# A change to a kernel

A Trainium2 kernel in Tile for eight cores. Each change is traced through the code before it is run; then its result is given, and at the end why.

## The inputs

From the reference program:

~~~python
kernel_name = 'mk_xattn_seq_d1_seqx_r2_543892'
~~~

The reference program's inputs, by name, type and shape, before any split over the cores:

~~~text
x: bfloat16 [2, 1024, 640]
ctx_768: bfloat16 [2, 2048, 384]
L0_xattn_Wq: bfloat16 [640, 640]
L0_xattn_Wk: bfloat16 [384, 640]
L0_xattn_Wv: bfloat16 [384, 640]
L0_xattn_Wq_ca: bfloat16 [4, 640]
L0_xattn_Wk_ca: bfloat16 [384, 640]
L0_xattn_Wv_ca: bfloat16 [384, 640]
L0_xattn_Wout: bfloat16 [640, 640]
L0_xattn_b_out: bfloat16 [640]
~~~

## The kernel

This version passes the check below.

~~~python
from contextlib import ExitStack
import ml_dtypes
import numpy as np
from concourse import bass, mybir
from concourse.libnrt import (
    PhysicalAddress,
    get_dma_mask_from_physical,
    logical_to_physical_core_id,
)
BF = mybir.dt.bfloat16
F32 = mybir.dt.float32
AF = mybir.ActivationFunctionType
ALU = mybir.AluOpType
AX = mybir.AxisListType
POOL = mybir.EngineType.Pool
SHIFT = 48.0
U = 99
NK = 2044
ISC = 80.0 ** -0.5
def input_shard_spec():
    return {
        "x": ("core_a", None, None),
        "ctx_768": ("core_a", None, None),
        "L0_xattn_Wk": (None, ("core_b", "hbm")),
        "L0_xattn_Wv": (None, ("core_b", "hbm")),
    }
def _consts():
    hd = np.arange(640)
    m = (hd[:, None] // 80 == np.arange(8)[None, :]).astype(np.float32)
    mask_hd = m.reshape(5, 128, 8).transpose(1, 0, 2).reshape(128, 40)
    p = np.arange(128)
    mask_g = ((p[:, None] % 32) // 4 == np.arange(8)[None, :]).astype(np.float32)
    rep = np.zeros((128, 128), np.float32)
    rep[:4] = p[None, :] % 4 == np.arange(4)[:, None]
    ident = np.eye(128, dtype=np.float32)
    cst = np.concatenate([ident, rep, mask_hd, mask_g], axis=1).astype(ml_dtypes.bfloat16)
    idx = np.linspace(0, 383, 1024).astype(np.int64)
    e = np.zeros((4, U, 256), np.float32)
    for j in range(4):
        for r in range(256):
            e[j, idx[256 * j + r] - 95 * j, r] = 1.0
    return cst, e.astype(ml_dtypes.bfloat16)
def _peer(arm, rank):
    chip = arm.logical - arm.logical % 8
    phys = logical_to_physical_core_id(chip + rank, arm.node_id_4)
    pa = PhysicalAddress.from_phys(phys, node_id=arm.node_id_4)
    mask = get_dma_mask_from_physical(int(arm) % 128, phys)
    return pa, mask
CH = ((0, 128), (128, 64), (192, 32), (224, 32))
OFF = (0, 0, 0, 32)
NC = len(CH)
def kernel(tc, ins, outs):
    nc = tc.nc
    out = outs[0]
    x = ins["x"][0]
    ctx = ins["ctx_768"][0]
    Wq, Wk, Wv = ins["L0_xattn_Wq"], ins["L0_xattn_Wk"], ins["L0_xattn_Wv"]
    Wqca, Wkca, Wvca = ins["L0_xattn_Wq_ca"], ins["L0_xattn_Wk_ca"], ins["L0_xattn_Wv_ca"]
    Wout, bout = ins["L0_xattn_Wout"], ins["L0_xattn_b_out"]
    cst_np, e_np = _consts()
    cst_d = nc.inline_tensor(cst_np, name="cst_tab")
    e_d = nc.inline_tensor(e_np, name="e_tab")
    groups = [list(range(8))]
    ENG = {
        mybir.EngineType.PE, mybir.EngineType.Activation, mybir.EngineType.DVE,
        mybir.EngineType.SP, mybir.EngineType.Pool,
    }
    with (
        tc.tile_pool(name="w", bufs=1) as wp,
        tc.tile_pool(name="pt", bufs=4) as ptp,
        tc.tile_pool(name="tmp", bufs=2) as tp,
        tc.tile_pool(name="ps", bufs=2, space=bass.MemoryType.PSUM) as ps,
        tc.tile_pool(name="po", bufs=2, space=bass.MemoryType.PSUM) as po,
        tc.tile_pool(name="pm", bufs=2, space=bass.MemoryType.PSUM) as pm,
        tc.manual_schedule(engines=ENG),
    ):
        def w(name, shape, dt=BF):
            return wp.tile(shape, dt, name=name)
        cst = w("cst", [128, 304])
        ident = cst[:, 0:128]
        rep = cst[0:4, 128:256]
        mhd = cst[:, 256:296].rearrange("p (k h) -> p k h", h=8)
        mg = cst[:, 296:304]
        wqca = w("wqca", [4, 640])
        wql = w("wql", [128, 5, 160])
        wkv = w("wkv", [128, 3, 2, 160])
        wqf = w("wqf", [128, 5, 640])
        wkca = w("wkca", [128, 3, 640])
        wvca = w("wvca", [128, 3, 640])
        wo = w("wo", [128, 5, 640])
        xT = w("xT", [128, 5, 1024])
        cT = w("cT", [128, 3, 2048])
        xa = w("xa", [128, 8, 8, 81])
        ca4 = w("ca4", [4, U])
        esel = w("esel", [U, 256])
        KVn = w("KVn", [128, 2, 16, 2, 128])
        QT = w("QT", [80, 2, 4, 256])
        KT = w("KT", [128, 16, 2, 128])
        P1 = w("P1", [128, 8, 800 + 32])
        warm = w("warm", [128, 512])
        def stile():
            return ps.tile([128, 2, 512], F32, name="s")
        def otile():
            return po.tile([128, 512], F32, name="o")
        def mtile():
            return pm.tile([128, 512], F32, name="m")
        flip = [0]
        def stt():
            flip[0] ^= 1
            return otile() if flip[0] else mtile()
        kq = lambda t: t.rearrange("(k p) n -> p k n", p=128)
        Vt = lambda kt, h, kk: KVn[:kk, 1, kt, h, 0:81]
        nc.vector.memset(warm[:], 0.0)
        jP = nc.gpsimd.partition_id() % 4
        nc.gpsimd.dma_start(out=ca4[:], in_=ctx[NK:NK + 4, bass.ds(jP * 95, U)])
        nc.gpsimd.dma_start(out=cst[:], in_=cst_d[:, :])
        nc.gpsimd.dma_start(out=wqca[:], in_=Wqca[:, :])
        jA = nc.scalar.partition_id() % 4
        nc.scalar.dma_start(out=wql[:], in_=kq(Wq[:, :])[:, :, bass.ds(jA * 160, 160)])
        for i in range(4):
            nc.sync.dma_start_transpose(out=xT[:, :, i * 256:(i + 1) * 256], in_=x[i * 256:(i + 1) * 256, :])
        def ld_ctx(eng, i):
            eng.dma_start_transpose(out=cT[:, :, i * 512:(i + 1) * 512], in_=ctx[i * 512:(i + 1) * 512, :])
        nc.scalar.dma_start(out=wkv[:, :, 0, :], in_=kq(Wk[:, :]))
        nc.scalar.dma_start(out=wkv[:, :, 1, :], in_=kq(Wv[:, :]))
        for i in range(4):
            ld_ctx(nc.sync, i)
        nc.vector.memset(KVn[:, 1, :, :, 80:81], 1.0)
        nc.gpsimd.memset(KVn[:, 0, 4:16, :, 80:128], 0.0)
        nc.gpsimd.memset(P1[:, :, 792:832], 0.0)
        nc.gpsimd.memset(xa[:, :, :, 80:81], 1.0)
        outr0 = w("outr0", [128, 8, 640])
        outrb = w("outrb", [128, 8, 640])
        outr = [outr0[:], outrb[0:64], outrb[64:96], outrb[96:128]]
        for q in (outr0, outrb):
            nc.gpsimd.memset(q[:].rearrange("p r n -> p (r n)").bitcast(F32), 0.0)
        mw = mtile()
        for i in range(9):
            nc.tensor.matmul(mw[:], lhsT=warm[:, 0:128], rhs=warm[:], start=True, stop=True)
        def q_piece(i):
            m = stt()
            for h in range(2):
                for k in range(5):
                    nc.tensor.matmul(
                        m[:80, h * 256:h * 256 + 256], lhsT=wql[:, k, h * 80:h * 80 + 80],
                        rhs=xT[:, k, i * 256:(i + 1) * 256], start=k == 0, stop=k == 4,
                    )
            nc.vector.tensor_copy(
                out=QT[:, :, i, :], in_=m[:80, :].rearrange("p (h q) -> p h q", h=2)
            )
        q_piece(0)
        q_piece(1)
        wbd = w("wbd", [128, 5, 8, 4])
        t0 = pm.tile([128, 5, 4], BF, name="m")
        for k in range(5):
            nc.tensor.transpose(t0[:, k, :], wqca[:, k * 128:(k + 1) * 128], ident[0:4, 0:4])
        nc.vector.tensor_tensor(
            wbd[:], t0[:].unsqueeze(2).broadcast_to([128, 5, 8, 4]),
            mhd.unsqueeze(3).broadcast_to([128, 5, 8, 4]), op=ALU.mult,
        )
        cab = w("cab", [128, 8, U])
        m = mtile()
        nc.tensor.matmul(m[:, 0:U], lhsT=rep, rhs=ca4[:], start=True, stop=True)
        nc.vector.tensor_tensor(
            cab[:], m[:, 0:U].unsqueeze(1).broadcast_to([128, 8, U]),
            mg.unsqueeze(2).broadcast_to([128, 8, U]), op=ALU.mult,
        )
        q_piece(2)
        q_piece(3)
        G = w("G", [128, 256])
        m = mtile()
        for k in range(5):
            for i in range(4):
                nc.tensor.matmul(
                    m[32 * i:32 * i + 32, 0:256], lhsT=wbd[:, k, :, :].rearrange("p h t -> p (h t)"),
                    rhs=xT[:, k, i * 256:(i + 1) * 256], start=k == 0, stop=k == 4,
                    tile_position=(0, 32 * i),
                )
        nc.vector.tensor_copy(out=G[:], in_=m[:, 0:256])
        def b_scores(sub, n):
            st = [stile() for _ in range(2)]
            for i in range(4):
                nc.tensor.matmul(
                    st[i // 2][:, i % 2, 0:4 * U], lhsT=G[32 * i:32 * i + 32, sub * 128:sub * 128 + 128],
                    rhs=cab[32 * i:32 * i + 32, 4 * n:4 * n + 4, :].rearrange("p h u -> p (h u)"),
                    start=True, stop=True, tile_position=(32 * i, 0),
                )
            for g in range(2):
                nc.scalar.activation(
                    out=P1[:, 4 * g:4 * g + 4, :].rearrange("p (i s) f -> p i s f", s=2)[
                        :, :, sub, 4 * n * U:4 * n * U + 4 * U],
                    in_=st[g][:, :, 0:4 * U], func=AF.Exp, scale=ISC,
                )
        def k_direct(h):
            m = stt()
            for k in range(3):
                nc.tensor.matmul(
                    m[:80, :], lhsT=wkv[:, k, 0, h * 80:h * 80 + 80], rhs=cT[:, k, 0:512],
                    start=k == 0, stop=k == 2,
                )
            nc.vector.tensor_copy(out=KT[:80, 0:4, h, :], in_=m[:80, :].rearrange("p (k q) -> p k q", k=4))
        def v_pair(kt):
            m = stt()
            for i in range(2):
                for k in range(3):
                    nc.tensor.matmul(
                        m[:, i * 160:i * 160 + 160], lhsT=cT[:, k, (kt + i) * 128:(kt + i + 1) * 128],
                        rhs=wkv[:, k, 1, :], start=k == 0, stop=k == 2,
                    )
            nc.vector.tensor_copy(
                out=KVn[:, 1, kt:kt + 2, :, 0:80], in_=m[:, 0:320].rearrange("p (k h d) -> p k h d", k=2, h=2)
            )
        def kv_tile(kt):
            m = stt() if kt < 12 else mtile()
            for k in range(3):
                nc.tensor.matmul(
                    m[:, 0:320], lhsT=cT[:, k, kt * 128:(kt + 1) * 128],
                    rhs=wkv[:, k, :, :].rearrange("p a n -> p (a n)"), start=k == 0, stop=k == 2,
                )
            nc.vector.tensor_copy(
                out=KVn[:, :, kt, :, 0:80], in_=m[:, 0:320].rearrange("p (a h d) -> p a h d", a=2, h=2)
            )
        def kt_tr(n):
            nc.sync.dma_start_transpose(
                out=KT[:, 4 * n:4 * n + 4, :, :].rearrange("p k h q -> p (k h) q"),
                in_=KVn[:, 0, 4 * n:4 * n + 4, :, :].rearrange("p k h d -> p (k h d)"),
            )
        b_scores(0, 0)
        k_direct(0)
        k_direct(1)
        b_scores(0, 1)
        v_pair(0)
        v_pair(2)
        b_scores(1, 0)
        for kt in range(4, 8):
            kv_tile(kt)
        kt_tr(1)
        b_scores(1, 1)
        for kt in range(8, 12):
            kv_tile(kt)
        kt_tr(2)
        car = w("car", [128, 3, 8, 4])
        nc.gpsimd.tensor_copy(out=car[:], in_=cT[:, :, NK:NK + 4].unsqueeze(2).broadcast_to([128, 3, 8, 4]))
        xn = w("xn", [128, 8, 640])
        for g in range(2):
            nc.gpsimd.dma_start(
                out=xn[:, 4 * g:4 * g + 4, :],
                in_=x[g * 512:(g + 1) * 512, :].rearrange("(k p) n -> p k n", p=128),
            )
        for g in range(8):
            nc.gpsimd.tensor_copy(out=xa[:, g, :, 0:80], in_=xn[:, g, :].rearrange("p (h d) -> p h d", d=80))
        nc.gpsimd.dma_start(out=esel[:], in_=e_d[bass.ds(jP, 1), :, :].rearrange("a u r -> (a u) r"))
        xb0 = w("xb0", [128, 640], F32)
        xb1 = w("xb1", [128, 2, 320], F32)
        xo0 = w("xo0", [128, 640])
        xo1 = w("xo1", [128, 2, 320])
        br0 = w("br0", [128, 640])
        br1 = w("br1", [128, 320])
        brow = bout[:].rearrange("(o n) -> o n", o=1)
        nc.gpsimd.dma_start(out=xo0[:], in_=x[bass.ds(jP * 256, 128), :])
        nc.gpsimd.dma_start(out=br0[:], in_=brow.broadcast_to([128, 640]))
        for n in range(2):
            nc.gpsimd.dma_start(
                out=xo1[64 * n:64 * n + 64, :, :],
                in_=x[bass.ds(jP * 256 + 128, 128), n * 320:n * 320 + 320].rearrange("(c p) n -> p c n", p=64),
            )
            nc.gpsimd.dma_start(
                out=br1[64 * n:64 * n + 64, :], in_=brow[:, n * 320:n * 320 + 320].broadcast_to([64, 320])
            )
        nc.gpsimd.tensor_tensor(xb0[:], xo0[:], br0[:], op=ALU.add)
        nc.gpsimd.tensor_tensor(xb1[:], xo1[:], br1[:].unsqueeze(1).broadcast_to([128, 2, 320]), op=ALU.add)
        v2bd = w("v2bd", [32, 8, 80])
        p2e = w("p2e", [32, 256])
        c1 = w("c1", [128, 8, 80])
        r1 = w("r1", [128, 8, 1], F32)
        c1T = w("c1T", [128, 5, U])
        q2T = w("q2T", [128, 5, U])
        k2bd = w("k2bd", [128, 5, 8, 4])
        fill = []
        def b_av(n):
            o = mtile()
            o4 = o[:, 0:324].rearrange("p (h d) -> p h d", d=81)
            for h in range(4):
                def one(h=h):
                    for kt in range(8):
                        hh = 4 * n + h
                        nc.tensor.matmul(
                            o4[:, h, :], lhsT=P1[:, kt, hh * U:hh * U + 128], rhs=xa[:, kt, hh, :],
                            start=kt == 0, stop=kt == 7,
                        )
                yield one
            def ev():
                nc.vector.reciprocal(r1[:U, 4 * n:4 * n + 4, :], o4[:U, :, 80:81])
                nc.vector.tensor_tensor(
                    c1[:U, 4 * n:4 * n + 4, :], o4[:U, :, 0:80],
                    r1[:U, 4 * n:4 * n + 4, :].broadcast_to([U, 4, 80]), op=ALU.mult,
                )
            ev()
        def b_late():
            yield from b_av(0)
            yield from b_av(1)
            def k2():
                o = mtile()
                o5 = o[:, 0:20].rearrange("p (m u) -> p m u", u=4)
                for m in range(5):
                    for k in range(3):
                        nc.tensor.matmul(
                            o5[:, m, :], lhsT=wkca[:, k, m * 128:(m + 1) * 128], rhs=cT[:, k, NK:NK + 4],
                            start=k == 0, stop=k == 2,
                        )
                nc.vector.tensor_tensor(
                    k2bd[:], o5.unsqueeze(2).broadcast_to([128, 5, 8, 4]),
                    mhd.unsqueeze(3).broadcast_to([128, 5, 8, 4]), op=ALU.mult,
                )
            yield k2
            def v2(n):
                o = mtile()
                for k in range(3):
                    nc.tensor.matmul(
                        o[:32, 0:320], lhsT=car[:, k, :, :].rearrange("p h t -> p (h t)"),
                        rhs=wvca[:, k, n * 320:(n + 1) * 320], start=k == 0, stop=k == 2,
                    )
                nc.vector.tensor_tensor(
                    v2bd[:, 4 * n:4 * n + 4, :], o[:32, 0:320].rearrange("p (h d) -> p h d", d=80),
                    mg[:32, 4 * n:4 * n + 4].unsqueeze(2).broadcast_to([32, 4, 80]), op=ALU.mult,
                )
            yield lambda: v2(0)
            yield lambda: v2(1)
            def tr():
                c1f = c1[:U].rearrange("p h d -> p (h d)")
                t1 = pm.tile([128, 5, 100], BF, name="m")
                for k in range(5):
                    nc.tensor.transpose(t1[:, k, 0:U], c1f[:, k * 128:(k + 1) * 128], ident[:U, :U])
                nc.vector.tensor_copy(out=c1T[:], in_=t1[:, :, 0:U])
            yield tr
            o = mtile()
            o5 = o[:, 0:5 * U].rearrange("p (m u) -> p m u", u=U)
            for m in range(5):
                def q2(m=m):
                    for k in range(5):
                        nc.tensor.matmul(
                            o5[:, m, :], lhsT=wqf[:, k, m * 128:(m + 1) * 128], rhs=c1T[:, k, :],
                            start=k == 0, stop=k == 4,
                        )
                yield q2
            nc.vector.tensor_copy(out=q2T[:], in_=o5)
            def sc2():
                o = mtile()
                for m in range(5):
                    nc.tensor.matmul(
                        o[:U, 0:32], lhsT=q2T[:, m, :], rhs=k2bd[:, m, :, :].rearrange("p h t -> p (h t)"),
                        start=m == 0, stop=m == 4,
                    )
                sc = o[:U, 0:32].rearrange("p (h t) -> p h t", t=4)
                mx = w("mx", [U, 8, 1], F32)
                nc.vector.reduce_max(mx[:], sc, axis=AX.X)
                d2 = w("d2", [U, 8, 4], F32)
                nc.vector.tensor_tensor(d2[:], sc, mx[:].broadcast_to([U, 8, 4]), op=ALU.subtract)
                nc.scalar.activation(out=d2[:], in_=d2[:], func=AF.Exp, scale=ISC)
                sm = w("sm", [U, 8, 1], F32)
                nc.vector.reduce_sum(sm[:], d2[:], axis=AX.X)
                nc.vector.reciprocal(sm[:], sm[:])
                p2 = w("p2", [U, 8, 4])
                nc.vector.tensor_tensor(p2[:], d2[:], sm[:].broadcast_to([U, 8, 4]), op=ALU.mult)
                return p2
            box = []
            yield lambda: box.append(sc2())
            def ex():
                o = mtile()
                nc.tensor.matmul(
                    o[:32, 0:256], lhsT=box[0][:].rearrange("p h t -> p (h t)"), rhs=esel[:], start=True, stop=True
                )
                nc.vector.tensor_copy(out=p2e[:], in_=o[:32, 0:256])
            yield ex
        ngrp = [nr * 4 // 128 for lo, nr in CH]
        hsn = [w(f"hsn{c}", [128, ngrp[c], 160]) for c in range(NC)]
        hsr = [w(f"hsr{c}", [CH[c][1], 4, 160]) for c in range(NC)]
        def send_hs(cc, c):
            nr = CH[c][1]
            g = 128 // nr
            for arm in tc.SwitchCoreId([POOL], n=256):
                r = arm.logical % 8
                b0, jj = r - r % 4, r % 4
                for d in range(4):
                    pa, mask = _peer(arm, b0 + d)
                    cc.remote_dma(
                        hsr[c][:, jj, :], hsn[c][nr * (d % g):nr * (d % g) + nr, d // g, :], remote_sem=cc.sems[c],
                        pid=pa.pnc, routing_id=pa.rid, dma_engine_mask=mask,
                    )
        def wait_hs(cc, c):
            for arm in tc.SwitchCoreId([POOL], n=256):
                r = arm.logical % 8
                tot = sum(bin(_peer(arm, r - r % 4 + q)[1]).count("1") for q in range(4))
                cc.wait_inc(cc.sems[c], tot, acquire=[hsr[c][:]])
        def send_res(cc, c, res):
            nr = CH[c][1]
            for arm in tc.SwitchCoreId([POOL], n=256):
                r = arm.logical % 8
                pa, mask = _peer(arm, 0)
                if c == 0:
                    parts = [(outr[c][:, r, :], res[:])]
                else:
                    parts = [
                        (outr[c][:, r, n * 320:n * 320 + 320], res[64 * n + OFF[c]:64 * n + OFF[c] + nr, :])
                        for n in range(2)
                    ]
                for dst, src in parts:
                    cc.remote_dma(
                        dst, src, remote_sem=cc.sems[NC + c],
                        pid=pa.pnc, routing_id=pa.rid, dma_engine_mask=mask,
                    )
        def store(cc, c):
            for arm in tc.SwitchCoreId([POOL], n=256):
                if arm.logical % 8 == 0:
                    tot = sum(bin(_peer(arm, q)[1]).count("1") for q in range(8)) * (1 if c == 0 else 2)
                    cc.wait_inc(cc.sems[NC + c], tot, acquire=[outr[c]])
            lo, nr = CH[c]
            ov = out[:, :, :].rearrange("b (d q) n -> q (b d) n", d=4)[lo:lo + nr]
            nst = 4 if c == 0 else 1
            for q in range(nst):
                k = 8 // nst
                nc.sync.dma_start(out=ov[:, q * k:q * k + k, :], in_=outr[c][:, q * k:q * k + k, :])
        def out_proj(cc, c):
            lo, nr = CH[c]
            hr = hsr[c][:].rearrange("p j n -> p (j n)")
            v2f = v2bd[:].rearrange("p h d -> p (h d)")
            hT = w(f"hT{c}", [128, 5, nr])
            res = w(f"res{c}", [128, 640 if c == 0 else 320])
            def trs(a, b):
                mt = mtile()
                for m in range(a, b):
                    oo = mt[:, (m - a) * nr:(m - a) * nr + nr]
                    nc.tensor.matmul(oo, lhsT=hr[:, m * 128:(m + 1) * 128], rhs=ident[:nr, :nr], start=True, stop=False)
                    nc.tensor.matmul(
                        oo, lhsT=v2f[:, m * 128:(m + 1) * 128], rhs=p2e[:, lo:lo + nr], start=False, stop=True,
                    )
                nc.vector.tensor_copy(
                    out=hT[:, a:b, :].rearrange("p m q -> p (m q)"), in_=mt[:, 0:(b - a) * nr]
                )
            if c == 0:
                yield lambda: trs(0, 4)
                yield lambda: trs(4, 5)
                for n in range(2):
                    def mm(n=n):
                        mt = mtile()
                        for k in range(5):
                            nc.tensor.matmul(
                                mt[:, 0:320], lhsT=hT[:, k, :], rhs=wo[:, k, n * 320:(n + 1) * 320],
                                start=k == 0, stop=k == 4,
                            )
                        nc.vector.tensor_tensor(
                            res[:, n * 320:(n + 1) * 320], mt[:, 0:320], xb0[:, n * 320:(n + 1) * 320], op=ALU.add
                        )
                    yield mm
            else:
                yield lambda: trs(0, 5)
                def mm():
                    mt = mtile()
                    for k in range(5):
                        for n in range(2):
                            nc.tensor.matmul(
                                mt[64 * n + OFF[c]:64 * n + OFF[c] + nr, 0:320], lhsT=hT[:, k, :],
                                rhs=wo[:, k, n * 320:(n + 1) * 320], start=k == 0, stop=k == 4,
                                tile_position=(0, 64 * n + OFF[c]),
                            )
                    for n in range(1 if nr == 64 else 2):
                        sl = slice(0, 128) if nr == 64 else slice(64 * n + OFF[c], 64 * n + OFF[c] + nr)
                        nc.vector.tensor_tensor(
                            res[sl, :], mt[sl, 0:320], xb1[sl, min(c - 1, 1), :], op=ALU.add
                        )
                yield mm
            yield lambda: send_res(cc, c, res)
        steps = [(c, i) for c, (lo, nr) in enumerate(CH) for i in range(16 * nr // 128)]
        NS = len(steps)
        acc = {}
        def scores(i):
            c, t = steps[i]
            lo, nr = CH[c]
            kp = 128 // nr
            s = stile()
            sf = s[:].rearrange("p a n -> p (a n)")
            for a in range(kp):
                for h in range(2):
                    o0 = (a * 2 + h) * 4 * nr
                    nc.tensor.matmul(
                        sf[:, o0:o0 + 4 * nr], lhsT=KT[0:80, kp * t + a, h, :], rhs=QT[:, h, :, lo:lo + nr],
                        start=True, stop=True,
                    )
            P = ptp.tile([128, 1024], BF, name="P")
            nc.scalar.activation(out=P[:], in_=sf, func=AF.Exp, scale=ISC, bias=-SHIFT)
            return P
        def av(i, P):
            c, t = steps[i]
            nr = CH[c][1]
            kp = 128 // nr
            ng = ngrp[c]
            if t == 0:
                if c == 0:
                    acc[c] = [otile()[:, 0:324].rearrange("p (g e) -> p g e", e=81) for h in range(2)]
                else:
                    o = otile()[:, 0:2 * ng * 81].rearrange("p (h g e) -> p h g e", h=2, e=81)
                    acc[c] = o
            for a in range(kp):
                kt = kp * t + a
                kk = 128 if kt < 15 else 124
                for h in range(2):
                    for g in range(ng):
                        o0 = (a * 2 + h) * 4 * nr + g * 128
                        o = acc[c][h][:, g, :] if c == 0 else acc[c][:, h, g, :]
                        nc.tensor.matmul(
                            o, lhsT=P[:kk, o0:o0 + 128], rhs=Vt(kt, h, kk),
                            start=kt == 0 and g == 0 and (h == 0 or c == 0), stop=kt == 15, skip_group_check=True,
                        )
        def evac(c):
            ng = ngrp[c]
            hv = hsn[c][:].rearrange("p g (h d) -> p h g d", h=2)
            rc = w(f"rc{c}", [128, 2, ng, 1], F32)
            for h in range(2 if c == 0 else 1):
                sl = slice(h, h + 1) if c == 0 else slice(0, 2)
                o = acc[c][h].unsqueeze(1) if c == 0 else acc[c]
                nc.vector.reciprocal(rc[:, sl], o[:, :, :, 80:81])
                nc.vector.tensor_tensor(
                    hv[:, sl], o[:, :, :, 0:80], rc[:, sl].broadcast_to([128, 1 if c == 0 else 2, ng, 80]),
                    op=ALU.mult,
                )
        def kv3():
            for kt in range(12, 16):
                yield lambda kt=kt: kv_tile(kt)
            kt_tr(3)
            nc.sync.dma_start(out=wkca[:], in_=kq(Wkca[:, :]))
            nc.sync.dma_start(out=wvca[:], in_=kq(Wvca[:, :]))
            nc.sync.dma_start(out=wqf[:], in_=kq(Wq[:, :]))
            nc.sync.dma_start(out=wo[:], in_=kq(Wout[:, :]))
        def pull(g):
            for f in g:
                f()
                return True
            return False
        def drain(g):
            while pull(g):
                pass
        gb = b_late()
        kg = kv3()
        fillers = [(0, 960, kg)] * 4 + [(4, 0, kg)]
        fillers += [(5, 648, gb)] * 8 + [(11, 200, gb)] + [(11, 960, gb)] * 2 + [(13, 495, gb)]
        fillers += [(14, 495, gb)] * 5 + [(16, 200, gb), (18, 256, gb)]
        with ExitStack() as es:
            cc = None
            og = {}
            Ps = {0: scores(0), 1: scores(1)}
            for i in range(NS):
                c, t = steps[i]
                if i == 5:
                    cc = es.enter_context(tc.collective(
                        replica_groups=groups, shared_outs=[*[q[:] for q in hsr], *outr], sems=2 * NC
                    ))
                    og = {q: out_proj(cc, q) for q in range(NC)}
                if i + 2 < NS:
                    Ps[i + 2] = scores(i + 2)
                av(i, Ps.pop(i))
                if t == 16 * CH[c][1] // 128 - 1:
                    evac(c)
                    send_hs(cc, c)
                used = 0
                while fillers and used < 900 and fillers[0][0] <= i:
                    e, k, g = fillers.pop(0)
                    pull(g)
                    used += k
                if i == 18:
                    drain(gb)
                    wait_hs(cc, 0)
                if 19 <= i <= 22:
                    pull(og[0])
                    if i == 22:
                        drain(og[0])
                if i == 25:
                    store(cc, 0)
                if i == 26:
                    wait_hs(cc, 1)
                if 27 <= i <= 28:
                    pull(og[1])
                    if i == 28:
                        drain(og[1])
                if i == 30:
                    wait_hs(cc, 2)
                    pull(og[2])
                if i == 31:
                    store(cc, 1)
            drain(og[2])
            wait_hs(cc, 3)
            drain(og[3])
            store(cc, 2)
            store(cc, 3)
~~~

## The check

Each version is built for the chip and then run in the instruction-level simulator with its race detector on. The run must end, and the outputs must be finite and agree with the reference within bounds. A version can fail by a data race, a semaphore race, a deadlock, NaN or inf, wrong values, a read of memory that it has not written, or a refusal by the build. The simulator fills memory that was never written with NaN and refuses most reads of bytes that still belong to an earlier tile. Tile gives a tile its slot at its first write; tiles of one tag take their slots in the order in which the code first writes them, while other ready work may be reordered; a deadlock over slots is found when the kernel is built.

## Change 1, to the kernel above

~~~diff
--- before.py
+++ after.py
@@ -94,7 +94,7 @@
         ca4 = w("ca4", [4, U])
         esel = w("esel", [U, 256])
         KVn = w("KVn", [128, 2, 16, 2, 128])
-        QT = w("QT", [80, 2, 4, 256])
+        QT = w("QT", [128, 2, 4, 256])
         KT = w("KT", [128, 16, 2, 128])
         P1 = w("P1", [128, 8, 800 + 32])
         warm = w("warm", [128, 512])
@@ -111,6 +111,8 @@
         kq = lambda t: t.rearrange("(k p) n -> p k n", p=128)
         Vt = lambda kt, h, kk: KVn[:kk, 1, kt, h, 0:81]
         nc.vector.memset(warm[:], 0.0)
+        nc.vector.memset(QT[64:128].rearrange("p h d q -> p (h d q)").bitcast(F32), 0.0)
+        nc.vector.memset(KT[64:128, 0:4].rearrange("p k h q -> p (k h q)").bitcast(F32), 0.0)
         jP = nc.gpsimd.partition_id() % 4
         nc.gpsimd.dma_start(out=ca4[:], in_=ctx[NK:NK + 4, bass.ds(jP * 95, U)])
         nc.gpsimd.dma_start(out=cst[:], in_=cst_d[:, :])
@@ -146,7 +148,7 @@
                         rhs=xT[:, k, i * 256:(i + 1) * 256], start=k == 0, stop=k == 4,
                     )
             nc.vector.tensor_copy(
-                out=QT[:, :, i, :], in_=m[:80, :].rearrange("p (h q) -> p h q", h=2)
+                out=QT[:80, :, i, :], in_=m[:80, :].rearrange("p (h q) -> p h q", h=2)
             )
         q_piece(0)
         q_piece(1)
@@ -211,7 +213,7 @@
                 out=KVn[:, 1, kt:kt + 2, :, 0:80], in_=m[:, 0:320].rearrange("p (k h d) -> p k h d", k=2, h=2)
             )
         def kv_tile(kt):
-            m = stt() if kt < 12 else mtile()
+            m = stt() if kt < 8 else mtile()
             for k in range(3):
                 nc.tensor.matmul(
                     m[:, 0:320], lhsT=cT[:, k, kt * 128:(kt + 1) * 128],
@@ -232,13 +234,11 @@
         v_pair(0)
         v_pair(2)
         b_scores(1, 0)
-        for kt in range(4, 8):
+        for kt in range(4, 7):
             kv_tile(kt)
+        b_scores(1, 1)
+        kv_tile(7)
         kt_tr(1)
-        b_scores(1, 1)
-        for kt in range(8, 12):
-            kv_tile(kt)
-        kt_tr(2)
         car = w("car", [128, 3, 8, 4])
         nc.gpsimd.tensor_copy(out=car[:], in_=cT[:, :, NK:NK + 4].unsqueeze(2).broadcast_to([128, 3, 8, 4]))
         xn = w("xn", [128, 8, 640])
@@ -463,11 +463,7 @@
                                 rhs=wo[:, k, n * 320:(n + 1) * 320], start=k == 0, stop=k == 4,
                                 tile_position=(0, 64 * n + OFF[c]),
                             )
-                    for n in range(1 if nr == 64 else 2):
-                        sl = slice(0, 128) if nr == 64 else slice(64 * n + OFF[c], 64 * n + OFF[c] + nr)
-                        nc.vector.tensor_tensor(
-                            res[sl, :], mt[sl, 0:320], xb1[sl, min(c - 1, 1), :], op=ALU.add
-                        )
+                    nc.vector.tensor_tensor(res[:], mt[:, 0:320], xb1[:, min(c - 1, 1), :], op=ALU.add)
                 yield mm
             yield lambda: send_res(cc, c, res)
         steps = [(c, i) for c, (lo, nr) in enumerate(CH) for i in range(16 * nr // 128)]
@@ -483,7 +479,7 @@
                 for h in range(2):
                     o0 = (a * 2 + h) * 4 * nr
                     nc.tensor.matmul(
-                        sf[:, o0:o0 + 4 * nr], lhsT=KT[0:80, kp * t + a, h, :], rhs=QT[:, h, :, lo:lo + nr],
+                        sf[:, o0:o0 + 4 * nr], lhsT=KT[:, kp * t + a, h, :], rhs=QT[:, h, :, lo:lo + nr],
                         start=True, stop=True,
                     )
             P = ptp.tile([128, 1024], BF, name="P")
@@ -523,9 +519,11 @@
                     hv[:, sl], o[:, :, :, 0:80], rc[:, sl].broadcast_to([128, 1 if c == 0 else 2, ng, 80]),
                     op=ALU.mult,
                 )
-        def kv3():
-            for kt in range(12, 16):
+        def kv23():
+            for kt in range(8, 16):
                 yield lambda kt=kt: kv_tile(kt)
+                if kt == 11:
+                    kt_tr(2)
             kt_tr(3)
             nc.sync.dma_start(out=wkca[:], in_=kq(Wkca[:, :]))
             nc.sync.dma_start(out=wvca[:], in_=kq(Wvca[:, :]))
@@ -540,8 +538,8 @@
             while pull(g):
                 pass
         gb = b_late()
-        kg = kv3()
-        fillers = [(0, 960, kg)] * 4 + [(4, 0, kg)]
+        kg = kv23()
+        fillers = [(0, 960, kg)] * 8 + [(4, 0, kg)]
         fillers += [(5, 648, gb)] * 8 + [(11, 200, gb)] + [(11, 960, gb)] * 2 + [(13, 495, gb)]
         fillers += [(14, 495, gb)] * 5 + [(16, 200, gb), (18, 256, gb)]
         with ExitStack() as es:
@@ -562,7 +560,7 @@
                     evac(c)
                     send_hs(cc, c)
                 used = 0
-                while fillers and used < 900 and fillers[0][0] <= i:
+                while fillers and used < 1200 and fillers[0][0] <= i:
                     e, k, g = fillers.pop(0)
                     pull(g)
                     used += k
@@ -575,11 +573,11 @@
                         drain(og[0])
                 if i == 25:
                     store(cc, 0)
-                if i == 26:
+                if i == 25:
                     wait_hs(cc, 1)
-                if 27 <= i <= 28:
+                if 26 <= i <= 27:
                     pull(og[1])
-                    if i == 28:
+                    if i == 27:
                         drain(og[1])
                 if i == 30:
                     wait_hs(cc, 2)
~~~

### Trace

1. Hunks in order, without judgement.
 - QT grows from 80 to 128 partitions, and its bytes per partition stay at 4096.
 - Two DVE memsets zero QT[64:128] and KT[64:128, 0:4] through an F32 view.
 - `q_piece` now writes QT[:80].
 - `kv_tile` uses `stt()` only for kt < 8. From kt 8 on it uses tag m.
 - `b_scores(1, 1)` moves between kv_tile(6) and kv_tile(7). Tiles 8..11 and `kt_tr(2)` leave the prologue.
 - In `out_proj`, the loop of adds over row slices becomes one add over 128 rows of `res`, `mt` and `xb1`.
 - The `scores` matmul contracts over 128 rows of KT and QT instead of 80.
 - `kv3` becomes `kv23`, giving 8 tiles with `kt_tr(2)` in the middle. The filler list gains 4 entries and the budget goes from 900 to 1200.
 - `wait_hs(cc, 1)` moves from i = 26 to 25, and the pulls of `og[1]` move to 26 and 27.

2. Does every row 80..127 of QT and KT have a writer before `scores(0)`? QT[64:128] is zeroed whole, then `out=QT[:80, :, i, :]` overwrites 64..79 for i = 0..3. For KT tiles 0..3, the memset zeroes 64..127 and `out=KT[:80, 0:4, h, :]` follows for h = 0, 1. For tiles 4..15, `kt_tr` transposes `KVn[:, 0, 4n:4n+4]`, whose columns 80..127 come from `nc.gpsimd.memset(KVn[:, 0, 4:16, :, 80:128], 0.0)`. Every extra product is 0 × 0, so the sums do not change. The overlapping writes stand in that program order in the code, and Tile tracks write-after-write dependencies. The views are contiguous with an even count of bf16 and start on partition 64, so the F32 form is legal.

3. Can the reordered KV tiles deadlock on PSUM slots? `av(0)` takes both slots of tag o (`acc[c] = [otile()... for h in range(2)]`) and holds them until `evac(0)` at i = 15. Tiles 8..15 run after that, and `m = stt() if kt < 8 else mtile()` keeps them off tag o. The `stt` calls are 4 q_piece, 2 k_direct, 2 v_pair and 4 kv_tile, all before `av(0)`. Each is evacuated by a DVE copy in its own function. The two `stile` slots in `b_scores(1, 1)` are freed by its two activations, which depend on nothing in kv_tile(7). No cycle appears.

4. Do K and V arrive in program order before use? With entries of 960 and a limit of 1200, two pulls happen per step: 960 < 1200, then 1920 stops.
 - i = 0 runs kt 8, 9. i = 1 runs 10, 11.
 - i = 2 resumes past kt 11, so it issues `kt_tr(2)`, then kt 12 and 13.
 - i = 3 runs 14, 15. i = 4 pulls the entry (4, 0), which issues `kt_tr(3)` and the weight loads and ends the generator.

 `scores(8)` is issued at i = 6 and `scores(12)` at i = 10. `av(8)` is at i = 8. All come after their writers. `scores(4)` at i = 2 needs `kt_tr(1)`, issued in the prologue after kv_tile(7). All these transposes are on the sync queue, so there is one transposing stream.

5. Does the larger budget disturb `gb`? The entries of 648 give two pulls per step, as before, at i = 5..8. At i = 11 the sums are 200, 1160, 2120, so k2, v2(0) and v2(1) all run there. At i = 13 tr runs. At i = 14 the sums are 495, 990, 1485, so three q2 pieces run, and the other two run at 15. The order inside the generator is fixed. The count is 4+4+1+2+1+5+1+1 = 19 yields against 8+1+2+1+5+1+1 = 19 entries. Each m tile is evacuated before the next but one is needed. `wkca` and `wvca` are loaded from i = 4, well before 11.

6. Can the earlier `wait_hs(cc, 1)` hang? Chunk 1 covers steps 16..23, so every core issues `send_hs(cc, 1)` at i = 23. On the Pool queue the order is send 1 at 23, `store(cc, 0)` and then `wait_hs(cc, 1)` at 25. The store wait on core 0 needs `send_res` of chunk 0, issued by all at i = 22. No core must pass its own wait before those sends. `og[1]` has three yields: trs at 26, then mm and send_res at 27. The semaphore counts are unchanged, and each chunk has its own semaphore.

7. Does the single add read only rows that the matmuls wrote? The writes go to `mt[64 * n + OFF[c]:64 * n + OFF[c] + nr, 0:320]`, with OFF = (0, 0, 0, 32).
 - c = 1, nr = 64: rows 0..63 and 64..127. All 128 are written.
 - c = 2, nr = 32, OFF 0: rows 0..31 and 64..95.
 - c = 3, nr = 32, OFF 32: rows 32..63 and 96..127.

 The new line reads `mt[:, 0:320]`, all 128 rows, for every c other than 0. For c = 2 rows 32..63 and 96..127 of this fresh `mtile()` have no writer. For c = 3 the unwritten rows are 0..31 and 64..95.

8. Might something else fill those rows? `mt = mtile()` is made inside `mm`, and the only writers of that tile are these ten matmuls. On trn2 a matmul sets the written bits for whole 32-partition quadrants and leaves data elsewhere alone, as the Trainium skill's PSUM page states. The missing rows are whole untouched quadrants, so not even a bit changes there. The slot, one of two of tag m, last held other tiles. The bytes of quadrants 1 and 3 therefore still belong to an earlier tile. `send_res` never sends those result rows, so values in `out` would be unaffected, but the check refuses the read itself.

9. Is the rest of that add sound? `xb1[:, 1, :]` is full: `xo1` and `br1` are loaded for both 64-row halves. `res` is [128, 320] for c > 0. The add has one PSUM input and two SBUF operands, all starting at partition 0, which is legal for DVE. The only fault is the reach of `mt`.

10. Weighing. K padding, slots, filler order and the moved wait all hold. The add for chunk 2, reached when `drain(og[2])` runs after the loop, reads two quadrants of `mt` that no instruction writes in that tile, on every schedule and every core. The removed row slices were what kept the read inside the written quadrants. Chunk 3 would repeat it. The forecast is that the simulator refuses the read of an earlier tile's bytes in chunk 2's add, before any output comparison.

Verdict before the run: it reads memory that it has not written, or goes out of bounds (chance of passing: 4 in 100).

### Result

The version read memory that it had not written, or went out of bounds.

~~~text
concourse.bass_interp.WorkerFailure: Worker process crashed during simulation: 3 (exit code 1)
Worker 3 raised RuntimeError: Attempt to read data for psum tensor m_6856 (id: 86) accessed memory that's potentially conflicting with
- m_4943 (line 106, id: 81)
~~~

## Trying a fix

Steps 7 and 8 of the trace found this fault. The refused psum tensor m_6856 (id: 86) is likely the `mt` of `mm` in `out_proj`, read by the add over `mt[:, 0:320]`; m_4943 (id: 81, line 106, its `mtile` line) is the earlier tag m tile whose bytes remain in the unwritten quadrants.

~~~diff
--- before.py
+++ after.py
@@ -464,5 +464,9 @@
                                 tile_position=(0, 64 * n + OFF[c]),
                             )
-                    nc.vector.tensor_tensor(res[:], mt[:, 0:320], xb1[:, min(c - 1, 1), :], op=ALU.add)
+                    for n in range(1 if nr == 64 else 2):
+                        sl = slice(0, 128) if nr == 64 else slice(64 * n + OFF[c], 64 * n + OFF[c] + nr)
+                        nc.vector.tensor_tensor(
+                            res[sl, :], mt[sl, 0:320], xb1[sl, min(c - 1, 1), :], op=ALU.add
+                        )
                 yield mm
             yield lambda: send_res(cc, c, res)
~~~

The slices are rows 0..127 for chunk 1, 0..31 and 64..95 for chunk 2, and 32..63 and 96..127 for chunk 3, exactly what the matmuls write and `send_res` sends. No tile or count changes. The remaining risk is a second fault hidden behind the refusal, in the zero padding, the moved KV tiles or the earlier `wait_hs(cc, 1)`; the trace found these sound, so a pass is likely. Chance of passing: 90 in 100.

The patched version passed the check.

The run confirms that restoring the row slices closes the fault, and the rest of the change passes with it; the patched version was not run on a chip. It is a cure: each add now reads rows that its matmuls wrote. It gives up the merged add of `out_proj`, for chunks 2 and 3 in effect. The other place to mend is the writing side, where `mt`'s missing rows could be filled. No other hunk was tested alone.

## Why change 1 failed

The rule, from the stated check, is that most reads of bytes still belonging to an earlier tile are refused, even where the results computed from them are dropped. In the passing kernel the slices `sl` kept each add inside the rows that its matmuls wrote.

On a chip no output is harmed: `send_res` sends only rows `64 * n + OFF[c]` onward, `nr` of them, so by the code only the checker objects (not run).

The trace in hindsight. The forecast was right. Step 7 decided it by counting rows for c = 2 and 3; step 8 rightly found no other writer and said `out` would be unaffected. Step 3's "Tiles 8..15 run after that" holds only if it means after `av(0)`: they run at i = 0..3, while the o slots are still held, and tag m is what saves them. Step 6 is false in "On the Pool queue the order is send 1 at 23, `store(cc, 0)` and then `wait_hs(cc, 1)`": by default `wait_inc` executes nothing and holds no engine; this core's later accesses of the acquired buffers wait. The patched version keeps the K padding, the filler order and the earlier wait, and it passed, which closes those doubts for the simulator. Whether chunk 2 or 3 raised the message is not shown; chunk 2 is likely, as its add comes first in the code.

To carry over. When adds over row slices are merged into one over a whole PSUM tile, list for each chunk the rows that have been written in that tile, by its matmuls or by any other writer, and check that they cover every row read, even rows whose results are dropped.
